# A change to a kernel

A Trainium2 kernel in raw Bass. Each change is traced through the code before it is run; then its result is given, and at the end why.

## The inputs

The reference program's inputs, by name, type and shape:

~~~text
x: float32 [64, 32, 512]
cond_128: float32 [64, 128]
fside_S_0: float32 [32]
L0_cond_W0: float32 [128, 128]
L0_cond_b0: float32 [128]
L0_cond_W1: float32 [128, 128]
L0_cond_b1: float32 [128]
L0_cond_W2: float32 [128, 8]
L0_cond_b2: float32 [8]
L0_cond_weight: float32 [8, 32, 32, 1]
L0_cond_bias_k: float32 [8, 32]
L0_ffn_W_gate: float16 [1792, 512]
L0_ffn_W_up: float16 [1792, 512]
L0_ffn_W_down: float16 [512, 1792]
L1_cond_weight: float32 [32, 8, 9]
L1_cond_c_weight: float32 [32, 128]
L1_ffn_W_base: float32 [512, 512]
L1_ffn_b_base: float32 [512]
L1_ffn_W_router: float32 [8, 512]
L1_ffn_A_stack: float32 [8, 16, 512]
L1_ffn_B_stack: float32 [8, 512, 16]
L2_cond_W0: float32 [128, 128]
L2_cond_b0: float32 [128]
L2_cond_W1: float32 [128, 128]
L2_cond_b1: float32 [128]
L2_cond_W2: float32 [128, 8]
L2_cond_b2: float32 [8]
L2_cond_weight: float32 [8, 32, 32, 1]
L2_cond_bias_k: float32 [8, 32]
L2_ffn_router_weight: float32 [64, 512]
L2_ffn_router_bias: float32 [64]
L2_ffn_expert_bias: float32 [64, 512]
L3_cond_W0: float32 [128, 128]
L3_cond_b0: float32 [128]
L3_cond_W1: float32 [128, 128]
L3_cond_b1: float32 [128]
L3_cond_W2: float32 [128, 8]
L3_cond_b2: float32 [8]
L3_cond_weight: float32 [8, 32, 32, 1]
L3_cond_bias_k: float32 [8, 32]
L3_ffn_weight: float32 [512, 512]
L3_ffn_bias: float32 [512]
L3_ffn_gate_w: float32 [8, 512]
L3_ffn_in_channel_scale: float32 [8, 512]
L3_ffn_out_channel_scale: float32 [8, 512]
~~~

## The kernel

This version passes the check below. Parts that the changes do not touch are left out, as marked.

~~~python
from contextlib import ExitStack
import concourse.bass as bass
from concourse import mybir
F32 = mybir.dt.float32
F32R = mybir.dt.float32r
ALU = mybir.AluOpType
ACT = mybir.ActivationFunctionType
AX = mybir.AxisListType.X
P = 128
D = 512
S = D // P
ROWS = 32
NB = 64
TB = P // ROWS
NT = NB // TB
GT = 4
G = NT // GT
GB = GT * TB
TOK = GT * P
K = 8
HID = 128
FF = 1792
M = FF // P
E1, RANK, TOP1 = 8, 16, 2
LORA_SCALE = 32.0 / RANK
AR = E1 * RANK + E1
E2 = 64
LOWEST = -3.0e38
E3 = 8
NPAD = 96
QUAD = 32
TAPS, PAD = 9, 4
CB = 3
DT, CG = 4, 8
Q = ROWS // CG
WIN = 64
ds = bass.ds
def build(nc, A, out):
    ctx = ExitStack()
    with ctx:
        def sb(name, shape, dt=F32):
            return ctx.enter_context(nc.sbuf_tensor(name, shape, dt))
        def sem(name):
            return ctx.enter_context(nc.semaphore(name))
        def views(t, *widths):
            at, out = 0, []
            for w in widths:
                out.append(t[:, at:at + w])
                at += w
            return out
        x_all = sb("x_all", [P, NT, D])
# ... lines 52 to 55 left out
        with ExitStack() as first:
            def sb0(name, dt):
                return first.enter_context(nc.sbuf_tensor(name, [P, 2, TOK], dt))
# ... lines 59 to 67 left out
        with ExitStack() as early:
            pack_d = early.enter_context(nc.sbuf_tensor("pack_d", [P, 3 * HID + 3 * K], F32))
            h1 = early.enter_context(nc.sbuf_tensor("h1", [P, 3, NB], F32))
            h2 = early.enter_context(nc.sbuf_tensor("h2", [P, 3, NB], F32))
            att_m = early.enter_context(nc.sbuf_tensor("att_m", [NB, 3, NT * K], F32))
# ... lines 73 to 90 left out
        with ExitStack() as first:
            wl0 = first.enter_context(nc.sbuf_tensor("wl0", [P, M, 2 * S * P + D], F32R))
# ... lines 93 to 97 left out
        with ExitStack() as first:
            def sb1(name, shape):
                return first.enter_context(nc.sbuf_tensor(name, shape, F32))
# ... lines 101 to 106 left out
        t1 = sb("t1", [P, GT, D])
        osc = sb("osc", [P, GT, D])
# ... lines 109 to 121 left out
        sgn = sb("sgn", [P, S, D], F32R)
# ... lines 123 to 125 left out
        y_dram = nc.dram_tensor("y_dram", (2, NB, ROWS * S, WIN), F32).ap()
        w_dram = nc.dram_tensor("w_dram", (ROWS, S, CB * P), F32).ap()
        bias_dram = nc.dram_tensor("bias_dram", (NB, 4, ROWS), F32).ap()
        ps = ctx.enter_context(nc.psum_tensor("ps", [P, 8, 512], F32))
        def bank(i):
            return ps[:, i, :]
        def halves(g):
            return (c_hi_odd, c_lo_odd) if g % 2 else (c_hi, c_lo)
        halves_x = prod[:].rearrange("p j k o -> p (j k o)").rearrange("p (r h s c) -> p r h s c", r=2, h=2, s=S)
        blk_odd = prod[:].rearrange("p j k o -> p (j k o)")[:, 0:TOK].rearrange("p (j n) -> p j n", j=GT)
        def blk_of(l, g):
            return blk_odd if l == 3 and g % 2 else blk
        exps3, shares3 = [bank(4)[:, n * P:n * P + GT * E3].rearrange("p (j e) -> p j e", e=E3) for n in (2, 3)]
        def cT3(g):
            return xs if g % 2 else cT
# ... lines 141 to 179 left out
        s_cT = [sem(f"s_cT{i}") for i in range(4)]
        s_product = [sem(f"s_product{i}") for i in range(4)]
        s_x_new = [sem(f"s_x_new{i}") for i in range(4)]
        s_c_hi = sem("s_c_hi")
        s_c_lo_even = sem("s_c_lo_even")
# ... lines 185 to 197 left out
        s_base_bias = sem("s_base_bias")
        s_w_hi = sem("s_w_hi")
        s_w_lo = sem("s_w_lo")
        s_router2 = sem("s_router2")
        s_shifted2 = sem("s_shifted2")
        s_exp2 = sem("s_exp2")
        s_wcat = sem("s_wcat")
        s_share = sem("s_share")
        s_wcat_turned = sem("s_wcat_turned")
        s_wT2 = sem("s_wT2")
        s_c_back = sem("s_c_back")
        s_t1 = sem("s_t1")
        s_t1_added = sem("s_t1_added")
        s_router3 = sem("s_router3")
        s_lgT3 = sem("s_lgT3")
        s_logits3 = sem("s_logits3")
        s_shifted3 = sem("s_shifted3")
        s_exp3 = sem("s_exp3")
        s_rcat = sem("s_rcat")
        s_rcat_turned = sem("s_rcat_turned")
        s_wT3 = sem("s_wT3")
        s_in_scale = sem("s_in_scale")
        s_out_scale = sem("s_out_scale")
        s_osc = sem("s_osc")
        s_scaled = sem("s_scaled")
        s_scaled_hi = sem("s_scaled_hi")
        s_scaled_lo_even = sem("s_scaled_lo_even")
        s_scaled_lo_odd = sem("s_scaled_lo_odd")
        s_bias3 = sem("s_bias3")
        s_rescaled = sem("s_rescaled")
        s_tail = sem("s_tail")
        s_out = sem("s_out")
        block = ctx.enter_context(nc.Block())
        COND = {0: 0, 2: 1, 3: 2}
        UPPER, SPARING = [4, 5, 6, 7], [5, 6, 7, 5]
        FIRST3 = ((2, 6), (3, 7), (0, 2), (1, 3))
        STG = 16 * Q * DT
        WLOADS = 16 * 2 * CB * Q
        LOADS1 = 16 * 10
        @block.sync
        def _(sp):
            xd = A["x"].rearrange("(j p) n -> p j n", p=P)
            od = out.rearrange("(j p) n -> p j n", p=P)
            sp.dma_start(pack_a[:], A["pack_a"]).then_inc(s_pack_a, 16)
            sp.dma_start(pack_d[:], A["pack_d"]).then_inc(s_pack_d, 16)
            sp.dma_start(pack_c[:], A["pack_c"]).then_inc(s_pack_c, 16)
            sp.dma_start(xs[:], xd[:, 0:GT, :]).then_inc(s_staged[0], 16)
            def bias(l, g):
                if l > 0 or g > 0:
                    before, done = (l, g * S) if g else (l - 1, G * S)
                    sp.wait_ge(s_cT[before], done)
                src = bias_dram[g * GB:(g + 1) * GB, l, :].unsqueeze(0).broadcast_to([P, GB, ROWS])
                sp.dma_start(bias_bc[:].rearrange("p (b o) -> p b o", o=ROWS), src).then_inc(s_bias_bc[l], 16)
            def regroup(g):
                for r in range(2):
                    sp.wait_ge(s_y[r], 16 * 2 * (g + 1))
                if g:
                    sp.wait_ge(s_cond_mm[1], g * Q)
                for dt in range(DT):
                    at = 2 - (dt + 1) // 2
                    for q in range(Q):
                        src = y_dram[(dt + 1) % 2, g * GB:(g + 1) * GB, q * P // Q:(q + 1) * P // Q, :]
                        sp.dma_start(stg[dt * ROWS:(dt + 1) * ROWS, q, :, at:at + WIN],
                                     src.rearrange("b p c -> p b c")).then_inc(s_staged[1], 16)
            def put_back(g):
                for j in range(g * GT, (g + 1) * GT):
                    sp.wait_ge(s_parted, j + 1)
                    dst = y_dram[:, j * TB:(j + 1) * TB].rearrange("h b (c s) n -> (b c) h (s n)", s=S)
                    sp.dma_start(dst, halves_x[:, j % 2].rearrange("p h s c -> p h (s c)")).then_inc(s_y[j % 2], 16)
            def stage(g):
                before, done = (2, g * S) if g else (0, G * S)
                sp.wait_ge(s_cond_mm[before], done)
                sp.wait_ge(s_x_new[1], (g + 1) * GT)
                sp.dma_start(xs[:], x_all[:, g * GT:(g + 1) * GT, :]).then_inc(s_staged[2], 16)
            sp.wait_ge(s_btab, 2)
            sp.dma_start(bias_dram, btab[:]).then_inc(s_bias_dram, 16)
            sp.wait_ge(s_bias_dram, 16)
            sp.wait_ge(s_slice[M - 1], 16)
            sp.dma_start(x_all[:], xd).then_inc(s_x, 16)
            sp.dma_start(w_dram, A["wconv"].rearrange("(s i) c n -> i s (c n)", s=S)).then_inc(s_w_dram, 16)
            sp.wait_ge(s_w_dram, 16)
# ... lines 279 to 285 left out
            for g in range(1, G):
                bias(0, g)
                sp.wait_ge(s_cond_mm[0], g * S)
                sp.dma_start(xs[:], xd[:, g * GT:(g + 1) * GT, :]).then_inc(s_staged[0], 16)
                put_back(g - 1)
                if g == 1:
                    sp.wait_ge(s_pad, 2)
                    regroup(0)
            bias(1, 0)
            sp.wait_ge(s_up, (G - 1) * M + 6)
            for n in range(4):
                at, h, to = n * ROWS, n // 2, n % 2
                rows = slice(h * WIN + to, (h + 1) * WIN, 2)
                for dst, src in ((war, "war"), (wbase, "wbase")):
                    sp.dma_start(dst[at:at + ROWS], A[src][rows]).then_inc(s_weights1, 16)
            for dst, src in ((bbase, "bbase"), (wlb, "wlb")):
                sp.dma_start(dst[:], A[src]).then_inc(s_weights1, 16)
            regroup(1)
            bias(1, 1)
            put_back(G - 1)
            regroup(2)
            bias(1, 2)
            sp.wait_ge(s_up, G * M)
            for dst, src in ((eb2, "eb2"), (inc3, "inc3"), (outc3, "outc3"), (wsg, "wsg"),
                             (wr2, "wr2"), (rb2, "rb2"), (wr3, "wr3"), (bias3, "bias3")):
                sp.dma_start(dst[:], A[src]).then_inc(s_weights23, 16)
            regroup(3)
            bias(1, 3)
            for g in range(G):
                stage(g)
                bias(2, g)
            for g in range(G):
                bias(3, g)
            for g in range(G):
                for j in range(g * GT, (g + 1) * GT):
                    sp.wait_ge(s_x_new[3], j + 1)
                    if j == NT - 1:
                        sp.wait_ge(s_tail, 1)
                    sp.dma_start(od[:, j, :], x_all[:, j, :]).then_inc(s_out, 16)
            sp.wait_ge(s_out, 16 * NT)
        @block.gpsimd
        def _(pool):
            pool.memset(wconv[:], 0.0).then_inc(s_wconv_zero, 1)
            def weights(m0, m1):
                for m in range(m0, m1):
                    pool.dma_start(wl0[:, m, :], A["wl0"][m]).then_inc(s_slice[m], 16)
            chain = [0]
            def step(ins):
                chain[0] += 1
                ins.then_inc(s_pool_step, 1)
                pool.wait_ge(s_pool_step, chain[0])
            def mix(i, q):
                a = att_bc[:, i, q * GT * K:(q + 1) * GT * K].rearrange("p (j k) -> p j k", k=K)
                step(pool.tensor_tensor(prod[:], a.unsqueeze(3).broadcast_to([P, GT, K, ROWS]),
                                        wk[:, i].unsqueeze(1).broadcast_to([P, GT, K, ROWS]), ALU.mult))
                for n in (4, 2):
                    step(pool.tensor_tensor(prod[:, :, 0:n], prod[:, :, 0:n], prod[:, :, n:2 * n], ALU.add))
                step(pool.tensor_tensor(agg[:, i, q * GT:(q + 1) * GT], prod[:, :, 0], prod[:, :, 1], ALU.add))
            def split_c(g):
                for s in (0, 2):
                    pool.wait_ge(s_c_hi, S * g + s + 1)
                    pool.tensor_tensor(c_lo[:, s], cT[:, s], c_hi[:, s].bitcast(F32), ALU.subtract).then_inc(s_c_lo_even, 1)
            def block_diagonal(l, g):
                if l == 3 and g > 0:
                    if g > 1:
                        pool.wait_ge(s_cond_mm[l], (g - 1) * S)
                elif not isinstance(g, int) or g > 0:
                    pool.wait_ge(s_cond_mm[l], g * S)
                elif l > 0:
                    pool.wait_ge(s_cond_mm[{2: 0, 3: 2}[l]], G * S)
                dst = blk_of(l, g)
                pool.tensor_tensor(dst[:].rearrange("p j (b o) -> p j b o", b=TB),
                                   agg[:, COND[l], ds(g * GT, GT)].unsqueeze(2).broadcast_to([P, GT, TB, ROWS]),
                                   bmask.unsqueeze(1).unsqueeze(3).broadcast_to([P, GT, TB, ROWS]),
                                   ALU.mult).then_inc(s_blk[l], 1)
            pool.wait_ge(s_pack_d, 16)
            weights(0, 3)
            pool.wait_ge(s_pack_c, 16)
            pool.wait_ge(s_attT, 1)
            pool.tensor_tensor(terms.rearrange("p (b o) -> p b o", o=ROWS),
                               attT[:, 0, 0:GB].unsqueeze(2).broadcast_to([P, GB, ROWS]),
                               kbias[:, 0:ROWS].unsqueeze(1).broadcast_to([P, GB, ROWS]), ALU.mult).then_inc(s_terms, 1)
            split_c(0)
            weights(3, M)
# ... lines 370 to 372 left out
            for i in (1, 2):
                for q in range(G):
                    mix(i, q)
            for n, (dt, at) in enumerate(((0, 1), (DT - 1, WIN))):
                pool.memset(stg[dt * ROWS:(dt + 1) * ROWS, :, :, at:at + 1], 0.0).then_inc(s_pad, 1)
                pool.wait_ge(s_pad, n + 1)
            def part(g):
                pool.wait_ge(s_x_new[0], GT * (g + 1))
                for j in range(g * GT, (g + 1) * GT):
                    if j >= 2:
                        pool.wait_ge(s_y[j % 2], 16 * (j // 2))
                    pool.tensor_copy(halves_x[:, j % 2],
                                     x_all[:, j, :].rearrange("p (s c h) -> p h s c", s=S, h=2)).then_inc(s_parted, 1)
            for g in range(1, G):
                block_diagonal(0, g)
                split_c(g)
                part(g - 1)
            def base_bias(g):
                for j in range(g * GT, (g + 1) * GT):
                    pool.tensor_tensor(x_all[:, j, :], x_all[:, j, :], bbase[:], ALU.add).then_inc(s_base_bias, 1)
            pool.wait_ge(s_weights1, LOADS1)
            pool.wait_ge(s_parted, NT - GT)
            for g in range(G - 1):
                base_bias(g)
            block_diagonal(2, 0)
            part(G - 1)
            pool.wait_ge(s_parted, NT)
            base_bias(G - 1)
            pool.wait_ge(s_weights23, 16 * 8)
            pool.wait_ge(s_w_hi, 4)
            half = P // 2
            pool.wait_ge(s_base_bias, NT)
            pool.tensor_tensor(eb_lo[:], eb2[:], eb_hi[:].bitcast(F32), ALU.subtract).then_inc(s_w_lo, 1)
            pool.wait_ge(s_w_lo, 1)
            for n, (w, src) in enumerate(((in_w, inc3), (out_w, outc3))):
                pool.tensor_tensor(w[half:P], src[half:P], w[half:P].bitcast(F32), ALU.subtract).then_inc(s_w_lo, 1)
                pool.wait_ge(s_w_lo, n + 2)
            def add_scaled(g):
                pool.wait_ge(s_staged[2], (g + 1) * 16)
                for j in range(GT):
                    pool.wait_ge(s_t1, g * GT + j + 1)
                    xg = x_all[:, ds(g * GT + j, 1), :]
                    pool.tensor_tensor(xg, xg, t1[:, j:j + 1, :], ALU.add).then_inc(s_t1_added, 1)
            with pool.Fori(1, G) as g:
                block_diagonal(2, g)
                add_scaled(g - 1)
            block_diagonal(3, 0)
            block_diagonal(3, 1)
            add_scaled(G - 1)
            def split_x(g):
                hi, lo = halves(g)
                for s in (0, 2):
                    pool.wait_ge(s_scaled_hi, S * g + s + 1)
                    pool.tensor_tensor(lo[:, s], cT3(g)[:, s], hi[:, s].bitcast(F32), ALU.subtract).then_inc(s_scaled_lo_even, 1)
            def bias_3(g):
                pool.wait_ge(s_cond_mm[3], S * (g + 1))
                for j in range(g * GT, (g + 1) * GT):
                    pool.tensor_tensor(x_all[:, j, :], x_all[:, j, :], bias3[:], ALU.add).then_inc(s_bias3, 1)
            def finish_3(g, js):
                pool.wait_ge(s_bias3, GT * (g + 1))
                for j in js:
                    pool.wait_ge(s_rescaled, g * GT + j + 1)
                    xg = x_all[:, g * GT + j, :]
                    pool.tensor_tensor(xg, xg, t1[:, j], ALU.add).then_inc(s_x_new[3], 1)
            bias_3(0)
            block_diagonal(3, 2)
            split_x(0)
            bias_3(1)
            block_diagonal(3, 3)
            for g in range(G - 1):
                finish_3(g, range(GT - 1))
                split_x(g + 1)
                finish_3(g, [GT - 1])
                if g + 2 < G:
                    bias_3(g + 2)
            finish_3(G - 1, range(GT - 1))
            pool.wait_ge(s_rescaled, NT)
            pool.tensor_tensor(x_all[:, NT - 1, 0:D // 2], x_all[:, NT - 1, 0:D // 2], t1[:, GT - 1, 0:D // 2],
                               ALU.add).then_inc(s_x_new[3], 1)
        @block.tensor
        def _(pe):
            def mm(o, l, r, start=True, stop=True):
                return pe.matmul(o, l, r, start=start, stop=stop)
            def cols(j):
                return slice(j * P, (j + 1) * P)
            pe.wait_ge(s_pack_a, 16)
            for i in range(3):
                mm(bank(i)[:, 0:NB], net_w0[:, i * HID:(i + 1) * HID], condT).then_inc(s_mlp, 1)
            pe.wait_ge(s_pack_d, 16)
            for i in range(3):
                pe.wait_ge(s_gelu, i + 1)
                mm(bank(3 + i)[:, 0:NB], net_w1[:, i * HID:(i + 1) * HID], h1[:, i]).then_inc(s_mlp, 1)
            for i in range(3):
                pe.wait_ge(s_gelu, 3 + i + 1)
                mm(bank(6)[0:NB, i * K:(i + 1) * K], h2[:, i], net_w2[:, i * K:(i + 1) * K]).then_inc(s_mlp, 1)
            pe.wait_ge(s_set, 2)
            for n in range(5):
                mm(bank(7)[:, 0:P], ones[:], ones[:])
            pe.wait_ge(s_att, 7)
            mm(bank(3)[:, 0:NT * K], selrep, att_m[:, 0]).then_inc(s_att_spread, 1)
            pe.wait_ge(s_pack_c, 16)
            pe.transpose(bank(0)[:, 0:NB], att_m[:, 0], ident[0:NB, 0:NB]).then_inc(s_att_turned, 1)
            pe.wait_ge(s_att, 9)
            mm(bank(2)[:, 0:2 * NT * K], selrep, att_m[:, 1:3].rearrange("b i n -> b (i n)")).then_inc(s_att_spread, 1)
            for i in (1, 2):
                ins = pe.transpose(bank(1)[:, (i - 1) * NB:i * NB], att_m[:, i], ident[0:NB, 0:NB])
            ins.then_inc(s_att_turned, 1)
            pe.wait_ge(s_terms, 1)
            mm(bank(0), ones[:], terms).then_inc(s_bias0, 1)
            def nothing():
                pass
            def cond_chunk(l, g, s, b):
                for j in range(GT):
                    x = x_all[:, g * GT + j, cols(s)] if l == 3 else xs[:, j, cols(s)]
                    ins = mm(bank(b)[:, cols(j)], x, blk_of(l, g)[:, j])
                ins.then_inc(s_cond_mm[l], 1)
            def cond(l, g, banks, before):
                if l == 3:
                    pe.wait_ge(s_x_new[2], GT * (g + 1))
                else:
                    pe.wait_ge(s_staged[l], 16 * (g + 1))
                pe.wait_ge(s_blk[l], g + 1)
                for s, b in enumerate(banks):
                    before[s]()
                    cond_chunk(l, g, s, b)
            def gate_up(g, m):
# ... lines 499 to 503 left out
                for u, done in ((0, s_gate), (1, s_up)):
                    passes = [(c, s) for s in range(S) for c in (c_hi, c_lo)]
                    arriving = m == 0 and u == 0
                    if arriving:
                        passes = [(c, s) for c in (c_hi, c_lo) for s in range(S)]
                    for c, s in passes:
                        if arriving and c is c_hi:
                            pe.wait_ge(s_c_hi, S * g + s + 1)
                        if arriving and c is c_lo:
                            pe.wait_ge(s_c_lo_odd if s % 2 else s_c_lo_even, 2 * g + s // 2 + 1)
                        first, last = s == 0 and c is c_hi, s == S - 1 and c is c_lo
                        ins = mm(bank(b + u), wl0[:, m, cols(u * S + s)], c[:, s], first, last)
                    ins.then_inc(done, 1)
            def down(g, m):
                pe.wait_ge(s_h_lo, g * M + m + 1)
                w = wl0[:, m, 2 * S * P:2 * S * P + D]
                for j in range(GT):
                    mm(bank(j), h_hi[:, m % 2, cols(j)], w, start=m == 0, stop=False)
                    ins = mm(bank(j), h_lo[:, m % 2, cols(j)], w, start=False, stop=m == M - 1)
                    if m == M - 1:
                        ins.then_inc(s_product[0], 1)
            def conv(g, q):
                if q == 0:
                    pe.wait_ge(s_staged[1], STG * (g + 1))
                for h in range(2):
                    ins = mm(bank(4 + q)[h * WIN:(h + 1) * WIN].rearrange("p (b a) -> p b a", a=ROWS),
                             wconv[:, q].rearrange("p t r o -> p (t r o)"),
                             stg[:, q, :, 1 + h * ROWS:1 + (h + 1) * ROWS])
                ins.then_inc(s_cond_mm[1], 1)
# ... lines 533 to 558 left out
            for l, i in COND.items():
                mm(bank(1)[0:NB, l * ROWS:(l + 1) * ROWS], attT[:, i], kbias[:, i * ROWS:(i + 1) * ROWS])
            mm(bank(1)[0:NB, ROWS:2 * ROWS], condT, cwT).then_inc(s_bias_mm, 1)
            with pe.Fori(0, G - 1) as g:
                layer0(g, True)
            layer0(G - 1, False)
            def lora_a_router(g):
                pe.wait_ge(s_weights1, LOADS1)
                pe.wait_ge(s_cT[1], GT * g + GT)
                for j in range(GT):
                    for s in range(S):
                        ins = mm(bank(4 + j)[:, 0:AR], cT[:, s, cols(j)], war[:, s], s == 0, s == S - 1)
                ins.then_inc(s_lora_a, 1)
            def base(g):
                for j in range(GT):
                    for s in range(S):
                        mm(bank(j), cT[:, s, cols(j)], wbase[:, s], s == 0, False)
            def turn_hm(g):
                for j in range(GT):
                    ins = pe.transpose(bank(4)[:, cols(j)], hm[:, j], ident)
                ins.then_inc(s_hm_turned, 1)
            def lora_b(g):
                pe.wait_ge(s_hmT, g + 1)
                for j in range(GT):
                    mm(bank(j), hmT[:, cols(j)], wlb[:], False, True).then_inc(s_product[1], 1)
            def layer1(g, more):
                base(g)
# ... lines 586 to 594 left out
                else:
# ... lines 596 to 599 left out
                    router2(0)
                pe.wait_ge(s_x_new[1], GT * (g + 1))
            def router2(g):
                pe.wait_ge(s_cT[2], S * (g + 1))
                for j in range(GT):
                    for s in range(S):
                        ins = mm(bank(4)[:, j * P:j * P + NPAD], cT[:, s, cols(j)], wr2[:, s], s == 0, s == S - 1)
                ins.then_inc(s_router2, 1)
            def turn_weights(g):
                pe.wait_ge(s_wcat, g + 1)
                for j in range(GT):
                    ins = pe.transpose(bank(4)[:, cols(j)], wcat[:, j], ident)
                ins.then_inc(s_wcat_turned, 1)
            def layer2(g, more):
# ... lines 614 to 621 left out
                for j in range(GT):
                    pe.wait_ge(s_t1, GT * g + j + 1)
                    mm(bank(j), wT[:, cols(j)], eb_hi[:], True, False)
                    mm(bank(j), wT[:, cols(j)], eb_lo[:], False, True).then_inc(s_product[2], 1)
                if more:
                    router2(g + 1)
                    pe.wait_ge(s_x_new[2], GT * (g + 1))
                else:
                    pe.wait_ge(s_w_hi, 4)
                    router3(0)
            def router3(g):
                pe.wait_ge(s_cT[3], S * (g + 1))
                for s in range(S):
                    for j in range(GT):
                        ins = mm(bank(4)[j * QUAD:(j + 1) * QUAD, 0:P], wr3[:, s, 0:QUAD], cT3(g)[:, s, cols(j)],
                                 s == 0, s == S - 1)
                ins.then_inc(s_router3, 1)
            def turn_logits3(g):
                pe.wait_ge(s_lgT3, g + 1)
                pe.transpose(bank(4)[:, P:2 * P], lgT[:], ident).then_inc(s_logits3, 1)
            def sign_product(g, j, chunks=range(S)):
                hi, lo = halves(g)
                if chunks[0] == 0:
                    pe.wait_ge(s_osc, GT * g + j + 1)
                passes = [(part, s) for s in chunks for part in (hi, lo)]
                if j == 0:
                    passes = [(part, s) for part in (hi, lo) for s in chunks]
                for part, s in passes:
                    if j == 0 and part is hi:
                        pe.wait_ge(s_scaled_hi, S * g + s + 1)
                    if j == 0 and part is lo:
                        pe.wait_ge(s_scaled_lo_odd if s % 2 else s_scaled_lo_even, 2 * g + s // 2 + 1)
                    first, last = s == 0 and part is hi, s == S - 1 and part is lo
                    ins = mm(bank(j), part[:, s, cols(j)], sgn[:, s], first, last)
                if last:
                    ins.then_inc(s_product[3], 1)
            def turn_routing(g):
                pe.wait_ge(s_rcat, g + 1)
                for j in range(GT):
                    ins = pe.transpose(bank(5)[:, cols(j)], rcat[:, j], ident)
                ins.then_inc(s_rcat_turned, 1)
            def in_scales(g):
                pe.wait_ge(s_wT3, g + 1)
                for s in range(S):
                    if g == 0 and s == 2:
                        pe.wait_ge(s_cT[3], S + 2)
                    mm(bank(4 + s), in_w[:, cols(s)], wT[:]).then_inc(s_in_scale, 1)
            def out_scales(g, js=range(GT)):
                for j in js:
                    if g == 0 and j == 2:
                        pe.wait_ge(s_cT[3], 2 * S)
                    if g:
                        pe.wait_ge(s_rescaled, GT * (g - 1) + j + 1)
                    mm(bank(j), wT[:, cols(j)], out_w[:]).then_inc(s_out_scale, 1)
            def cond3(g):
                cond(3, g, UPPER, [(lambda s=s: pe.wait_ge(s_scaled, S * (g - 1) + s + 1)) for s in range(S)])
            lora_a_router(0)
            pe.wait_ge(s_x_new[0], G * GT)
            with pe.Fori(0, G - 1) as g:
                layer1(g, True)
            layer1(G - 1, False)
            with pe.Fori(0, G - 1) as g:
                layer2(g, True)
            layer2(G - 1, False)
            pe.wait_ge(s_x_new[2], 2 * GT)
            pe.wait_ge(s_blk[3], 2)
            for n, (s, b) in enumerate(FIRST3):
                if b < 4:
                    pe.wait_ge(s_x_new[2], GT * (G - 1) + b + 1)
                cond_chunk(3, 1, s, b)
                if n == 0:
                    turn_logits3(0)
            turn_routing(0)
            in_scales(0)
            out_scales(0)
            for g in range(G - 1):
                sign_product(g, 0)
                router3(g + 1)
                sign_product(g, 1, (0, 1))
                turn_logits3(g + 1)
                sign_product(g, 1, (2, 3))
                sign_product(g, 2)
                turn_routing(g + 1)
                sign_product(g, 3, (0, 1))
                in_scales(g + 1)
                sign_product(g, 3, (2, 3))
                out_scales(g + 1)
                if g + 2 < G:
                    cond3(g + 2)
            for j in range(GT):
                sign_product(G - 1, j)
        @block.scalar
        def _(act):
            def copy(o, i):
                return act.activation(o, i, ACT.Copy)
            act.dma_start(pack_b[:], A["pack_b"]).then_inc(s_pack_b, 16)
            act.wait_ge(s_set, 1)
            act.activation(scrap[:], scrap[:], ACT.Gelu)
            act.wait_ge(s_pack_a, 16)
            for n, dst in enumerate((h1, h2)):
                for i in range(3):
                    at = 3 * n + i
                    act.wait_ge(s_mlp, at + 1)
                    act.activation(dst[:, i], bank(at)[:, 0:NB], ACT.Gelu, bias=net_b[:, at:at + 1]).then_inc(s_gelu, 1)
            act.wait_ge(s_att, 3)
            act.activation(att[:], att[:], ACT.Exp).then_inc(s_aexp, 1)
            act.wait_ge(s_att_turned, 1)
            copy(attT[:, 0], bank(0)[:, 0:NB]).then_inc(s_attT, 1)
            act.wait_ge(s_att_turned, 2)
            copy(attT[:, 1:3].rearrange("p i n -> p (i n)"), bank(1)[:, 0:2 * NB]).then_inc(s_attT, 1)
            act.activation(scrap[:], scrap[:], ACT.Silu)
            act.wait_ge(s_bias0, 1)
            copy(bias_bc[:], bank(0)).then_inc(s_bias_bc[0], 16)
            copy(att_bc[:, 1:3].rearrange("p i n -> p (i n)"), bank(2)[:, 0:2 * NT * K]).then_inc(s_att_bc, 1)
            act.wait_ge(s_mix0, 3)
            copy(att_bc[:, 0], bank(3)[:, 0:NT * K]).then_inc(s_att_bc, 1)
            def split_c(g):
                for s in range(S):
                    act.wait_ge(s_cT[0], S * g + s + 1)
                    copy(c_hi[:, s], cT[:, s]).then_inc(s_c_hi, 1)
            def layer0(g, more):
                for m in range(M):
                    n = g * M + m
                    act.wait_ge(s_gate, n + 1)
                    act.activation(silu[:, m % 2], bank(4 + 2 * (m % 2)), ACT.Silu).then_inc(s_silu, 1)
                    act.wait_ge(s_h, n + 1)
                    copy(h_hi[:, m % 2], hff[:, m % 2]).then_inc(s_h_hi, 1)
                if more:
                    split_c(g + 1)
# ... lines 751 to 756 left out
            def exp(s_ready, s_done, g, width):
                act.wait_ge(s_ready, g + 1)
                act.activation(ex[:, :, 0:width], lg[:, :, 0:width], ACT.Exp).then_inc(s_done, 1)
            for g in range(G):
# ... lines 761 to 763 left out
                if g == 2:
                    act.wait_ge(s_weights23, 16 * 8)
                    act.wait_ge(s_product[0], G * GT)
                    for dst, src in ((eb_hi, eb2), (in_w, inc3), (out_w, outc3)):
                        copy(dst[:], src[:]).then_inc(s_w_hi, 1)
                    act.activation(sgn[:], wsg[:], ACT.Sign).then_inc(s_w_hi, 1)
            def scaled(g, j):
                act.wait_ge(s_c_back, GT * g + j + 1)
                act.activation(t1[:, j], bank(j), ACT.Copy, scale=stat[:, 3, j:j + 1]).then_inc(s_t1, 1)
            def layer2(g, more):
                exp(s_shifted2, s_exp2, g, E2)
                act.wait_ge(s_share, g + 1)
                scaled(g, 0)
                scaled(g, 1)
                act.wait_ge(s_wcat_turned, g + 1)
                copy(wT[:], bank(4)).then_inc(s_wT2, 1)
                scaled(g, 2)
                scaled(g, 3)
                if more:
                    act.wait_ge(s_t1_added, GT * (g + 1))
# ... lines 784 to 786 left out
            for g in range(G):
# ... lines 788 to 793 left out
                def high(n):
                    act.wait_ge(s_scaled, S * g + n + 1)
                    copy(halves(g)[0][:, n], cT3(g)[:, n]).then_inc(s_scaled_hi, 1)
                def out_scale(j):
                    act.wait_ge(s_out_scale, GT * g + j + 1)
                    copy(osc[:, j], bank(j)).then_inc(s_osc, 1)
                if g == 0:
                    out_scale(0)
# ... lines 802 to 810 left out
        def _(dve):
            def tt(o, a, b, op):
                return dve.tensor_tensor(o, a, b, op)
# ... lines 814 to 817 left out
            dve.wait_ge(s_mlp, 9)
            tt(flat, bank(6)[0:NB, 0:3 * K], b2, ALU.add).then_inc(s_att, 1)
            dve.wait_ge(s_att, 1)
            dve.tensor_reduce(st0[:, 0], att[:], AX, ALU.max).then_inc(s_att, 1)
            dve.wait_ge(s_att, 2)
            tt(att[:], att[:], st0[:, 0].unsqueeze(2).broadcast_to([NB, 3, K]), ALU.subtract).then_inc(s_att, 1)
            dve.wait_ge(s_aexp, 1)
            dve.tensor_reduce(st0[:, 0], att[:], AX, ALU.add).then_inc(s_att, 1)
            dve.wait_ge(s_att, 4)
            dve.reciprocal(st0[:, 1], st0[:, 0]).then_inc(s_att, 1)
            dve.wait_ge(s_att, 5)
            tt(att[:], att[:], st0[:, 1].unsqueeze(2).broadcast_to([NB, 3, K]), ALU.mult).then_inc(s_att, 1)
            dve.wait_ge(s_att, 6)
            for i in range(3):
                tt(att_m[:, i].rearrange("b (j k) -> b j k", k=K), jmask.rearrange("b (j k) -> b j k", k=K),
                   att[:, i].unsqueeze(1).broadcast_to([NB, NT, K]), ALU.mult).then_inc(s_att, 1)
            dve.wait_ge(s_pack_c, 16)
            dve.wait_ge(s_att_spread, 1)
            for n in range(2):
# ... lines 837 to 839 left out
                tt(prod0[:, js], a.unsqueeze(3).broadcast_to(half), wk[:, 0].unsqueeze(1).broadcast_to(half),
                   ALU.mult).then_inc(s_mix0, 1)
                dve.wait_ge(s_mix0, 2 * n + 1)
                dve.tensor_reduce(agg[:, 0, js], prod0[:, js].rearrange("p j k o -> p j o k"), AX, ALU.add).then_inc(s_mix0, 1)
                dve.wait_ge(s_mix0, 2 * n + 2)
                half = [P, GT // 2, TB, ROWS]
                tt(blk[:, js].rearrange("p j (b o) -> p j b o", b=TB), agg[:, 0, js].unsqueeze(2).broadcast_to(half),
                   bmask.unsqueeze(1).unsqueeze(3).broadcast_to(half), ALU.mult).then_inc(s_blk_half if n == 0 else s_blk[0], 1)
            def cond(l, g, banks):
                dve.wait_ge(s_bias_bc[l], 16 * (g + 1))
                for s in range(S):
                    dve.wait_ge(s_cond_mm[l], S * g + s + 1)
                    tt(cT[:, s], bank(banks[s]), bias_bc[:], ALU.add).then_inc(s_cT[l], 1)
            def cond1(g):
                def turn(q):
                    dve.wait_ge(s_cond_mm[1], Q * g + q + 1)
                    if q >= 2:
                        dve.wait_ge(s_cT[1], Q * g + q - 1)
                    dve.transpose(tr[:, q % 2], bank(4 + q)).then_inc(s_turned1, 1)
                def add(q):
                    dve.wait_ge(s_turned1, Q * g + q + 1)
                    t = tr[:, q % 2].rearrange("p (b s o) -> p s b o", s=S, o=CG)
                    v = bias_bc[:].rearrange("p (b o) -> p b o", o=ROWS)[:, :, q * CG:(q + 1) * CG]
                    o = cT[:].rearrange("p s (b o) -> p s b o", o=ROWS)[:, :, :, q * CG:(q + 1) * CG]
                    tt(o, t, v.unsqueeze(1).broadcast_to([P, S, GB, CG]), ALU.add).then_inc(s_cT[1], 1)
                dve.wait_ge(s_bias_bc[1], 16 * (g + 1))
                for two in ((0, 1), (2, 3)):
# ... lines 867 to 870 left out
            def residual(l, g):
                for j in range(GT):
                    dve.wait_ge(s_product[l], GT * g + j + 1)
                    xt = x_all[:, ds(g * GT + j, 1), :]
                    tt(xt, xt, bank(j).unsqueeze(1), ALU.add).then_inc(s_x_new[l], 1)
            def split_c(g):
                for s in (1, 3):
                    dve.wait_ge(s_c_hi, S * g + s + 1)
                    tt(c_lo[:, s], cT[:, s], c_hi[:, s].bitcast(F32), ALU.subtract).then_inc(s_c_lo_odd, 1)
            def layer0(g, more):
                for m in range(M):
                    n = g * M + m
                    dve.wait_ge(s_silu, n + 1)
                    dve.wait_ge(s_up, n + 1)
                    tt(hff[:, m % 2], silu[:, m % 2], bank(5 + 2 * (m % 2)), ALU.mult).then_inc(s_h, 1)
                    dve.wait_ge(s_h_hi, n + 1)
                    tt(h_lo[:, m % 2], hff[:, m % 2], h_hi[:, m % 2].bitcast(F32), ALU.subtract).then_inc(s_h_lo, 1)
# ... lines 888 to 896 left out
            dve.wait_ge(s_btab, 1)
            tt(btab[:, 1], btab[:, 1], fside, ALU.add).then_inc(s_btab, 1)
            with dve.Fori(0, G - 1) as g:
                layer0(g, True)
            layer0(G - 1, False)
            def bc(v, n):
                return v.unsqueeze(2).broadcast_to([P, GT, n])
            def alone():
                dve.memset(scrap[:], 0.0)
            def linker(base, per, g):
                n = [0]
                def link(ins, apart=False):
                    n[0] += 1
                    ins.then_inc(s_dve_step, 1)
                    dve.wait_ge(s_dve_step, base + per * g + n[0])
                    if apart:
                        alone()
                link.count = n
                return link
# ... lines 916 to 918 left out
            def route1(g):
# ... lines 920 to 941 left out
                tt(hm[:].rearrange("p j (e r) -> p j e r", r=RANK), h,
                   c.unsqueeze(3).broadcast_to([P, GT, E1, RANK]), ALU.mult).then_inc(s_hm, 1)
            dve.memset(t8[:], -1.0).then_inc(s_set, 1)
            dve.wait_ge(s_set, 3)
# ... lines 946 to 951 left out
            cond(2, 0, SPARING)
            dve.wait_ge(s_base_bias, NT)
            residual(1, G - 1)
            def route2(g):
# ... lines 956 to 972 left out
                link(dve.tensor_copy(wcat[:, :, 0:E2].bitcast(F32R), lg[:]))
                tt(stat[:, 3], stat[:, 0], stat[:, 2], ALU.mult).then_inc(s_share, 1)
                tt(wcat[:, :, E2:2 * E2], lg[:], wcat[:, :, 0:E2], ALU.subtract).then_inc(s_wcat, 1)
                assert link.count[0] == PER2
            def final2(g):
                for j in range(GT):
                    dve.wait_ge(s_product[2], GT * g + j + 1)
                    dve.wait_ge(s_t1_added, GT * g + j + 1)
                    xt = x_all[:, ds(g * GT + j, 1), :]
                    dve.scalar_tensor_tensor(xt, bank(j).unsqueeze(1), stat[:, 2, j:j + 1], xt, ALU.mult,
                                             ALU.add).then_inc(s_x_new[2], 1)
            with dve.Fori(0, G - 1) as g:
                route2(g)
# ... lines 986 to 991 left out
            def route3(g):
# ... lines 993 to 998 left out
                dve.wait_ge(s_exp3, g + 1)
                link(dve.tensor_reduce(stat[:, 1], exps3, AX, ALU.add))
                link(dve.reciprocal(stat[:, 2], stat[:, 1]))
                link(tt(e, exps3, bc(stat[:, 2], E3), ALU.mult))
                r4 = rcat[:].rearrange("p j (q k) -> p j q k", q=4)
                for q in (0, 2):
# ... lines 1005 to 1008 left out
                tt(r4[:, :, 3, 0:E3], e, r4[:, :, 0, 0:E3], ALU.subtract).then_inc(s_rcat, 1)
            def scale_in(g, chunks):
                for s in chunks:
                    dve.wait_ge(s_in_scale, S * g + s + 1)
                    tt(cT3(g)[:, s], cT3(g)[:, s], bank(4 + s), ALU.mult).then_inc(s_scaled, 1)
            def split_x(g, s):
                hi, lo = halves(g)
                dve.wait_ge(s_scaled_hi, S * g + s + 1)
                tt(lo[:, s], cT3(g)[:, s], hi[:, s].bitcast(F32), ALU.subtract).then_inc(s_scaled_lo_odd, 1)
            def scale_out(g, js):
                for j in js:
                    dve.wait_ge(s_product[3], GT * g + j + 1)
                    if g:
                        dve.wait_ge(s_x_new[3], GT * (g - 1) + j + 1)
                    tt(t1[:, j], osc[:, j], bank(j), ALU.mult).then_inc(s_rescaled, 1)
            def cond3(g, chunks):
                dve.wait_ge(s_bias_bc[3], 16 * (g + 1))
                for n, (s, b) in enumerate(chunks):
                    dve.wait_ge(s_cond_mm[3], S * g + n + 1)
                    tt(cT3(g)[:, s], bank(b), bias_bc[:], ALU.add).then_inc(s_cT[3], 1)
            for g in range(G):
                if g:
                    scale_out(g - 1, range(1))
                route3(g)
                if g == 0:
                    cond3(1, FIRST3)
                if g:
                    scale_out(g - 1, range(1, GT - 1))
                scale_in(g, (0, 1))
                if g:
                    scale_out(g - 1, range(GT - 1, GT))
                scale_in(g, (2, 3))
                split_x(g, 1)
                split_x(g, 3)
                if 0 < g < G - 1:
                    cond3(g + 1, [(s, UPPER[s]) for s in range(S)])
            scale_out(G - 1, range(GT))
            dve.wait_ge(s_bias3, NT)
            dve.wait_ge(s_rescaled, NT)
            tt(x_all[:, NT - 1, D // 2:D], x_all[:, NT - 1, D // 2:D], t1[:, GT - 1, D // 2:D], ALU.add).then_inc(s_tail, 1)
def kernel(**inputs):
    import numpy as np
    import concourse.bacc as bacc
    from concourse.bass_utils import run_bass_kernel_spmd as launch
    v = {n: np.asarray(a) for n, a in inputs.items()}
    def cols(a):
        return a.reshape(*a.shape[:-1], P, S).swapaxes(-1, -2).reshape(a.shape)
    def rows(a):
        return a.reshape(P, S, a.shape[-1])
    def everywhere(a):
        return np.broadcast_to(a, (P, *a.shape))
    conds = ("L0_cond_", "L2_cond_", "L3_cond_")
    def nets(what):
        return [v[c + what] for c in conds]
    def padded(a, n):
        o = np.zeros((*a.shape[:-1], n), a.dtype)
        o[..., :a.shape[-1]] = a
        return o
    b2 = np.broadcast_to(np.concatenate([v[c + "b2"] for c in conds]), (NB, 3 * K))
    wk = np.stack([np.tile(v[c + "weight"][..., 0].transpose(2, 0, 1), (TB, 1, 1)) for c in conds], 1)
    kbias = np.stack([np.tile(v[c + "bias_k"], (NT, 1)) for c in conds], 1)
    bmask = np.repeat(np.eye(TB, dtype=np.float32), ROWS, 0)
    selrep = np.zeros((NB, TB, ROWS), np.float32)
    selrep[np.arange(NB), np.arange(NB) % TB] = 1
    jmask = np.zeros((NB, NT, K), np.float32)
    jmask[np.arange(NB), np.arange(NB) // TB] = 1
    cw = v["L1_cond_weight"]
    wconv = np.zeros((S, ROWS, CB, S, ROWS), np.float32)
    ig = cw.shape[1]
    for r in range(S):
        for tap in range(TAPS):
            at = r + tap - PAD + S
            for o in range(ROWS):
                i0 = o // ig * ig
                wconv[at % S, i0:i0 + ig, at // S, r, o] = cw[o, :, tap]
    def four(a):
        o = np.zeros((4, P // 4, a.shape[1]), a.dtype)
        o[:, :a.shape[0]] = a
        return o.reshape(P, -1)
    gu = np.stack([v["L0_ffn_W_gate"], v["L0_ffn_W_up"]])
    gu = gu.reshape(2, M, P, P, S).transpose(1, 3, 0, 4, 2).reshape(M, P, 2 * S * P)
    dn = cols(np.ascontiguousarray(v["L0_ffn_W_down"].T)).reshape(M, P, D)
    def beside(*parts):
        return np.concatenate([a.reshape(a.shape[0], -1) for a in parts], 1)
    a_r = np.concatenate([v["L1_ffn_A_stack"].reshape(E1 * RANK, D), v["L1_ffn_W_router"]])
    host = {
        "x": cols(v["x"].reshape(NB * ROWS, D)),
        "pack_a": beside(v["cond_128"].T, *nets("W0"), *nets("b0"), *nets("b1")),
        "pack_d": beside(*nets("W1"), *nets("W2")),
        "pack_b": beside(b2, selrep, jmask, np.broadcast_to(v["fside_S_0"], (NB, ROWS))),
        "pack_c": beside(wk, kbias, bmask, np.eye(P, dtype=np.float32), v["L1_cond_c_weight"].T),
        "bbase": everywhere(cols(v["L1_ffn_b_base"])), "wl0": np.concatenate([gu, dn], 2),
        "wconv": wconv.reshape(P, CB, P), "wbase": cols(rows(v["L1_ffn_W_base"].T)), "war": rows(a_r.T),
        "wlb": cols(v["L1_ffn_B_stack"].transpose(0, 2, 1).reshape(E1 * RANK, D)),
        "wr2": padded(rows(v["L2_ffn_router_weight"].T), NPAD), "rb2": everywhere(v["L2_ffn_router_bias"]),
        "eb2": np.tile(cols(v["L2_ffn_expert_bias"]), (2, 1)),
        "wr3": padded(rows(v["L3_ffn_gate_w"].T), NPAD),
        "wsg": cols(rows(v["L3_ffn_weight"].T)), "bias3": everywhere(cols(v["L3_ffn_bias"])),
        "inc3": four(cols(v["L3_ffn_in_channel_scale"])), "outc3": four(cols(v["L3_ffn_out_channel_scale"])),
    }
    nc = bacc.Bacc("TRN2", target_bir_lowering=False, num_devices=1)
    arrays, aps = {}, {}
    for name, a in host.items():
        a = np.ascontiguousarray(a)
        arrays["in_" + name] = a
        aps[name] = nc.dram_tensor("in_" + name, a.shape, mybir.dt.from_np(a.dtype), kind="ExternalInput").ap()
    out = nc.dram_tensor("out_x", (NB * ROWS, D), F32, kind="ExternalOutput").ap()
# ... lines 1116 to 1120 left out
~~~

## The check

Each version is built for the chip and then run in the instruction-level simulator with its race detector on. The run must end, and the outputs must be finite and agree with the reference within bounds. A version can fail by a data race, a semaphore race, a deadlock, NaN or inf, wrong values, a read of memory that it has not written, or a refusal by the build. The simulator fills memory that was never written with NaN and refuses most reads of bytes that still belong to an earlier tile.

## Change 1, to the kernel above

~~~diff
--- before.py
+++ after.py
@@ -231,6 +231,7 @@
         COND = {0: 0, 2: 1, 3: 2}
         UPPER, SPARING = [4, 5, 6, 7], [5, 6, 7, 5]
         FIRST3 = ((2, 6), (3, 7), (0, 2), (1, 3))
+        HALVES = (slice(0, D // 2), slice(D // 2, D))
         STG = 16 * Q * DT
         WLOADS = 16 * 2 * CB * Q
         LOADS1 = 16 * 10
@@ -319,10 +320,12 @@
             for g in range(G):
                 for j in range(g * GT, (g + 1) * GT):
                     sp.wait_ge(s_x_new[3], j + 1)
-                    if j == NT - 1:
-                        sp.wait_ge(s_tail, 1)
-                    sp.dma_start(od[:, j, :], x_all[:, j, :]).then_inc(s_out, 16)
-            sp.wait_ge(s_out, 16 * NT)
+                    if j < NT - 1:
+                        sp.dma_start(od[:, j, :], x_all[:, j, :]).then_inc(s_out, 16)
+            sp.dma_start(od[:, NT - 1, HALVES[0]], x_all[:, NT - 1, HALVES[0]]).then_inc(s_out, 16)
+            sp.wait_ge(s_tail, 1)
+            sp.dma_start(od[:, NT - 1, HALVES[1]], x_all[:, NT - 1, HALVES[1]]).then_inc(s_out, 16)
+            sp.wait_ge(s_out, 16 * (NT + 1))
         @block.gpsimd
         def _(pool):
             pool.memset(wconv[:], 0.0).then_inc(s_wconv_zero, 1)
@@ -447,8 +450,8 @@
                     bias_3(g + 2)
             finish_3(G - 1, range(GT - 1))
             pool.wait_ge(s_rescaled, NT)
-            pool.tensor_tensor(x_all[:, NT - 1, 0:D // 2], x_all[:, NT - 1, 0:D // 2], t1[:, GT - 1, 0:D // 2],
-                               ALU.add).then_inc(s_x_new[3], 1)
+            n = HALVES[0]
+            pool.tensor_tensor(x_all[:, NT - 1, n], x_all[:, NT - 1, n], t1[:, GT - 1, n], ALU.add).then_inc(s_x_new[3], 1)
         @block.tensor
         def _(pe):
             def mm(o, l, r, start=True, stop=True):
@@ -708,8 +711,15 @@
                 out_scales(g + 1)
                 if g + 2 < G:
                     cond3(g + 2)
-            for j in range(GT):
+            for j in range(GT - 1):
                 sign_product(G - 1, j)
+            pe.wait_ge(s_osc, NT)
+            for n in HALVES:
+                for s in range(S):
+                    for part in halves(G - 1):
+                        ins = mm(bank(GT - 1)[:, n], part[:, s, cols(GT - 1)], sgn[:, s, n],
+                                 s == 0 and part is halves(G - 1)[0], s == S - 1 and part is halves(G - 1)[1])
+                ins.then_inc(s_product[3], 1)
         @block.scalar
         def _(act):
             def copy(o, i):
@@ -1042,10 +1052,16 @@
                 split_x(g, 3)
                 if 0 < g < G - 1:
                     cond3(g + 1, [(s, UPPER[s]) for s in range(S)])
-            scale_out(G - 1, range(GT))
+            scale_out(G - 1, range(GT - 1))
+            for h, n in enumerate(HALVES):
+                dve.wait_ge(s_product[3], NT + h)
+                if h == 0:
+                    dve.wait_ge(s_x_new[3], NT - GT)
+                tt(t1[:, GT - 1, n], osc[:, GT - 1, n], bank(GT - 1)[:, n], ALU.mult).then_inc(s_rescaled, 1)
             dve.wait_ge(s_bias3, NT)
-            dve.wait_ge(s_rescaled, NT)
-            tt(x_all[:, NT - 1, D // 2:D], x_all[:, NT - 1, D // 2:D], t1[:, GT - 1, D // 2:D], ALU.add).then_inc(s_tail, 1)
+            dve.wait_ge(s_rescaled, NT + 1)
+            n = HALVES[1]
+            tt(x_all[:, NT - 1, n], x_all[:, NT - 1, n], t1[:, GT - 1, n], ALU.add).then_inc(s_tail, 1)
 def kernel(**inputs):
     import numpy as np
     import concourse.bacc as bacc
~~~

### Trace

1. Hunks in order.
   - Constants: `HALVES` is columns 0:256 and 256:512.
   - SP: tile 15 leaves in two DMAs. The first comes after `s_x_new[3]` reaches 16, the second after `s_tail`. The final wait is 16*17.
   - Pool: the same add on `x_all[:, 15, 0:256]`, written with `n`.
   - PE: `sign_product` runs for j 0..2. Tile 15 is then two eight-matmul groups into bank 3, columns 0:256 and 256:512, each incrementing `s_product[3]`.
   - DVE: `scale_out` covers j 0..2, then two half multiplies follow, each incrementing `s_rescaled`. The final add waits for `s_rescaled` 17.

2. SP counts. Tiles 0..14 issue 15 DMAs, and tile 15 issues two, for 17 in all. `sp.wait_ge(s_out, 16 * (NT + 1))` is 272 = 16*17. For j=15 the loop still runs `wait_ge(s_x_new[3], 16)`. Pool supplies increments 1..12 for g 0..2, three more from `finish_3(G - 1, range(GT - 1))`, and the sixteenth from the half add. The first half DMA therefore reads only columns that Pool has finished. `s_tail` guards the other half. The two destinations are disjoint column ranges of one row block, so no write overlaps another.

3. Does Pool's wait still mean the same thing? `s_rescaled` reaches 12 over g 0..2, 15 after j 0..2 of g=3, 16 after the first half and 17 after the second. `pool.wait_ge(s_rescaled, NT)` opens at 16, when `t1[:, 3, 0:256]` is written. Pool reads exactly that range, while DVE may be writing `t1[:, 3, 256:512]`; the bytes are disjoint. Only DVE increments this semaphore, so no second producer can meet the wait. `bias3` for tile 15 precedes it through `pool.wait_ge(s_bias3, GT * (g + 1))` in `finish_3`, which is 16.

4. DVE guards. The old code for g=3, j=3 waited for `s_x_new[3]` at 4*2+3+1 = 12. The new `NT - GT` is 12 as well, so `t1[:, 3]` from g=2 has been consumed by Pool before it is overwritten. The read of `osc[:, 3, n]` follows `s_product[3]` >= 16, which PE reaches only after `pe.wait_ge(s_osc, NT)`. The last add waits `s_rescaled` 17, which covers its own producer on the same engine, as a same-engine read after write needs. `s_bias3` 16 covers the bias.

5. PE operands. `halves(3)` returns `(c_hi_odd, c_lo_odd)`, the same objects each call, so `is` works as in `sign_product`. First half: start at s=0 hi, stop at s=3 lo. Second half: the same. `sgn[:, s, n]` has 256 moving columns and the output has 256 fp32 columns, inside one bank. The split operands were awaited by `sign_product(3, 0)`, whose `s_scaled_hi` and lo waits cover all four chunks. Bank 3 previously held `out_scales(3)` j=3, copied by ACT into `osc[:, 3]`; `s_osc` 16 orders that copy before the first write.

6. Do the accumulation bits hurt? The second group's start clears bits over the whole 2 KiB bank, but the first group is already complete and its data stay. By the Trainium skill's PSUM page, bits are cleared and bytes are not. No further matmul adds into columns 0:256, so the sums remain right.

7. Could the waits form a cycle? PE's tail waits only for `s_osc`. Its last copies need `s_out_scale` 16, issued earlier in `out_scales(3)`. DVE waits for PE's 16 and 17, Pool waits for DVE, and SP waits for Pool and DVE. DVE's own waits for Pool, `s_x_new[3]` 12 and `s_bias3` 16, are for earlier work of Pool, so there is no cycle. (ACT's lines for g=3 are partly omitted.)

8. What stands between the two engines on bank 3? The first group's last matmul does `ins.then_inc(s_product[3], 1)`, giving 16. DVE passes `dve.wait_ge(s_product[3], NT + h)` with h=0 and runs `tt(t1[:, 3, n], osc[:, 3, n], bank(3)[:, n], ALU.mult)`, reading bank 3 on all 128 partitions. PE meanwhile has no wait before the h=1 group: its next instruction is `mm(bank(3)[:, 256:512], ...)` with start set, followed by seven more. Nothing makes PE wait for `s_rescaled` 16.

9. Do disjoint columns save it? The Trainium skill's PSUM page says a TensorE write and a VectorE read of the same bank and 32-partition quadrant must not run together, whether or not the columns are disjoint, and that the chip raises `PSUM_COLLISION` instead of stalling. Here all four quadrants match. In the old version `s_product[3]` 16 came after the last write to bank 3, so its reader was alone.

10. Is the overlap real in time? Eight matmuls of 256 columns take roughly 8*107 ns warm, close to 0.9 µs, and they begin straight after the group that releases DVE. The DVE multiply of 256 fp32 elements lasts a few hundred ns and starts as soon as the semaphore arrives, unless DVE is still on `scale_out` for j=2. That tile's product was ready half a tile earlier, so DVE is normally waiting. In any case no line orders the two.

11. The second read, h=1, waits for 17, after PE's last write, so it is safe. Pool touches no PSUM.

12. Weighing: counts, shapes, SBUF ranges and numeric results all close. The one open fault is bank 3, where PE writes columns 256:512 while DVE reads columns 0:256. The forecast is a race report for a PSUM bank conflict. The remaining doubt is whether the detector judges by bank or by byte; by byte the version would pass.

Verdict before the run: it fails with a data race (chance of passing: 22 in 100).

### Result

The version failed with a data race.

~~~text
PsumBankConflict: PSUM bank conflict (core 0): DVE READ(ps) and the earlier PE WRITE(ps) both use PSUM bank 3, partitions 0-31, and nothing orders them: the earlier instruction is PE instruction #2180 and engine DVE is only synchronized with PE instructions through #2172.
Prior Instruction I-2277 :  PE Matmult out=[dt.float32@ps_set+1792:[[4096, 128], [1, 256]]] in=[dt.float32r@sgn_set+1792:[[2048, 128], [1, 256]], dt.float32r@c_lo_odd_set+1920:[[2048, 128], [1, 128]]] start_tensor_calc=False stop_tensor_calc=True tile_size=(128, 128) tile_position=(0, 0)  update:S[s_product3]++1
Current Instruction I-3509 : DVE TensorTensor wait:S[s_x_new3]>=12 out=[dt.float32@t1_set+1536:[[2048, 128], [1, 256]]] in=[dt.float32@osc_set+1536:[[2048, 128], [1, 256]], dt.float32@ps_set+1536:[[4096, 128], [1, 256]]] op=AluOpType.mult  update:S[s_rescaled]++1
~~~

## Trying a fix

Steps 8 and 9 found it: the DVE multiply on `ps_set+1536` needs bank 3, where PE #2180 still writes `ps_set+1792`, while DVE knows PE only through #2172, eight matmuls earlier. The second half needs a bank of its own; bank 7 is idle by then, and both halves keep their overlap.

~~~diff
--- before.py
+++ after.py
@@ -233,4 +233,5 @@
         FIRST3 = ((2, 6), (3, 7), (0, 2), (1, 3))
         HALVES = (slice(0, D // 2), slice(D // 2, D))
+        TAIL = (GT - 1, UPPER[-1])
         STG = 16 * Q * DT
         WLOADS = 16 * 2 * CB * Q
@@ -715,8 +716,8 @@
                 sign_product(G - 1, j)
             pe.wait_ge(s_osc, NT)
-            for n in HALVES:
+            for n, b in zip(HALVES, TAIL):
                 for s in range(S):
                     for part in halves(G - 1):
-                        ins = mm(bank(GT - 1)[:, n], part[:, s, cols(GT - 1)], sgn[:, s, n],
+                        ins = mm(bank(b)[:, n], part[:, s, cols(GT - 1)], sgn[:, s, n],
                                  s == 0 and part is halves(G - 1)[0], s == S - 1 and part is halves(G - 1)[1])
                 ins.then_inc(s_product[3], 1)
@@ -1058,5 +1059,5 @@
                 if h == 0:
                     dve.wait_ge(s_x_new[3], NT - GT)
-                tt(t1[:, GT - 1, n], osc[:, GT - 1, n], bank(GT - 1)[:, n], ALU.mult).then_inc(s_rescaled, 1)
+                tt(t1[:, GT - 1, n], osc[:, GT - 1, n], bank(TAIL[h])[:, n], ALU.mult).then_inc(s_rescaled, 1)
             dve.wait_ge(s_bias3, NT)
             dve.wait_ge(s_rescaled, NT + 1)
~~~

DVE reads bank 3 while PE writes bank 7, and reads bank 7 only after `s_product[3]` 17. The new risk is the old content of bank 7: DVE's last `scale_in` read gives `s_scaled` 16, ACT's `high` waits for that, and PE waits for `s_scaled_hi` 16 in `sign_product(3, 0)`. Counts and SBUF ranges stay as they were. A use of bank 7 in a left-out ACT line is unlikely, so a pass is expected. Chance of passing: 92 in 100.

The patched version passed the check.

The pass confirms that the check finds nothing unordered on banks 3 and 7, and that counts and values hold. It settles nothing about the chip. The patch cures the fault: the second group writes another bank, no wait is added, and DVE may still start after the first group. The forecast's order for bank 7 rests partly on left-out lines: `high` is printed, its calls are not. Speed was not timed.

## Why change 1 failed

The rule is in the message and in the Trainium skill's PSUM page: two engines may not use one bank and quadrant unordered, whatever the columns. The old tail signalled 16 only after its last write to bank 3.

A chip would be harmed if the two accesses overlap in time. The skill page gives `PSUM_COLLISION` with status 1004, and colliding readers mostly get wrong data. Not run on a chip.

The trace in hindsight. The forecast of the trace was right. Steps 8 and 9 decided it, and both hold.

The recounts hold: 17 output DMAs and 272 for the last wait, `s_rescaled` 12, 15, 16 and 17, and the wait value 12, which the message also prints for `s_x_new3`.

The result settles the doubt in step 12: for two engines in PSUM the detector judges by bank and partitions, not by byte. The overlap time in step 10 is an estimate and was not needed, since missing order was enough. Step 7 noted that ACT's lines are partly left out, and the verdict did not rest on them. The patched version left counts and waits alone and passed, which bears out that bank 3 was the one open fault.

To carry over. When one PSUM result is split into column groups so that a reader can start after the first, check that the next group's matmuls go to another bank or wait for that read; disjoint columns of one bank and quadrant do not separate two engines.
